# A change to a kernel

A Trainium2 kernel in raw Bass. Each change is traced through the code before it is run; then its result is given, and at the end why.

## The inputs

From the reference program:

~~~python
kernel_name = 'mk_gnn_ffn_d4_gnn_r64_d198d8'
~~~

The reference program's inputs, by name, type and shape:

~~~text
x: float32 [128, 768]
src: int32 [4224]
dst: int32 [4224]
edge_weight: float32 [4224]
L0_gnn_W1: float32 [768, 6144]
L0_gnn_a_src1: float32 [8, 768]
L0_gnn_a_dst1: float32 [8, 768]
L0_gnn_b1: float32 [6144]
L0_gnn_W2: float32 [6144, 768]
L0_gnn_a_src2: float32 [1, 768]
L0_gnn_a_dst2: float32 [1, 768]
L0_gnn_b2: float32 [768]
L0_ffn_v_w: float32 [768]
L0_ffn_v_b: float32 []
L0_ffn_gate_w: float32 [768, 8]
L0_ffn_gate_b: float32 [8]
L0_ffn_w1: float32 [8, 768, 48]
L0_ffn_b1: float32 [8, 48]
L0_ffn_w2: float32 [8, 48, 768]
L0_ffn_b2: float32 [8, 768]
L0_ffn_out_w: float32 [2, 768]
L0_ffn_out_b: float32 [768]
L0_ffn_bk_scale: float32 [768]
L1_gnn_W: float32 [768, 768]
L1_gnn_b: float32 [768]
L1_ffn_Wg: float32 [768, 4]
L1_ffn_bg: float32 [4]
L1_ffn_Wge: float32 [4, 768, 8]
L1_ffn_bge: float32 [4, 8]
L1_ffn_W1: float32 [32, 768, 48]
L1_ffn_b1: float32 [32, 48]
L1_ffn_W2: float32 [32, 48, 768]
L1_ffn_b2: float32 [32, 768]
L2_gnn_Wd: float32 [768, 24]
L2_gnn_bd: float32 [24]
L2_gnn_Wu: float32 [24, 768]
L2_gnn_bu: float32 [768]
L2_gnn_W1: float32 [768, 256]
L2_gnn_b1: float32 [256]
L2_gnn_W2: float32 [256, 768]
L2_gnn_b2: float32 [768]
L2_ffn_w_in: float32 [64, 768]
L2_ffn_g_in: float32 [768]
L2_ffn_w_out: float32 [768, 32]
L2_ffn_g_out: float32 [32]
L3_gnn_W1: float32 [768, 768]
L3_gnn_b1: float32 [768]
L3_gnn_W2: float32 [768, 768]
L3_gnn_b2: float32 [768]
L3_ffn_wq: float32 [768, 768]
L3_ffn_bq: float32 [768]
L3_ffn_wk: float32 [768, 768]
L3_ffn_bk: float32 [768]
L3_ffn_wv: float32 [768, 768]
L3_ffn_bv: float32 [768]
L3_ffn_wo: float32 [768, 768]
L3_ffn_bo: float32 [768]
L3_ffn_ln1_g: float32 [768]
L3_ffn_ln1_b: float32 [768]
L3_ffn_ln2_g: float32 [768]
L3_ffn_ln2_b: float32 [768]
L3_ffn_fc1_w: float32 [48, 768]
L3_ffn_fc1_b: float32 [48]
L3_ffn_fc2_w: float32 [768, 48]
L3_ffn_fc2_b: float32 [768]
L3_ffn_r_ln_g: float32 [768]
L3_ffn_r_ln_b: float32 [768]
L3_ffn_r_in_w: float32 [512, 768]
L3_ffn_r_in_b: float32 [512]
L3_ffn_r_o1_w: float32 [512, 1024]
L3_ffn_r_o1_b: float32 [512]
L3_ffn_r_o2_w: float32 [256, 512]
L3_ffn_r_o2_b: float32 [256]
L3_ffn_r_o3_w: float32 [4, 256]
L3_ffn_r_o3_b: float32 [4]
L3_ffn_lra_down: float32 [3, 256, 768]
L3_ffn_lra_up: float32 [3, 768, 256]
~~~

## The kernel

This version passes the check below. Parts that the changes do not touch are left out, as marked.

~~~python
import concourse.bass as bass
from concourse import mybir
from contextlib import ExitStack
F32 = mybir.dt.float32
BF16 = mybir.dt.bfloat16
I32 = mybir.dt.int32
ALU = mybir.AluOpType
ACT = mybir.ActivationFunctionType
AX = mybir.AxisListType
P = 128
D = 768
C = D // P
UNIT = C * D
SLOTS = 8
EDGES = 4224
EC = EDGES // P
HEADS1 = 8
WIN = 512
# ... lines 19 to 26 left out
G1N, E1N = 4, 8
H0 = E0 * F0
H1N = G1N * E1N * F0
DOWN = 24
HID2 = 256
BIT = 32
RHD = 512
AH, AD = 12, 64
# ... lines 35 to 40 stand in the diff
for _name, _n in (("gat_b1", 48), ("bq", 6), ("bk", 6), ("ln1_g", 6), ("ln1_b", 6), ("r_ln_g", 6),
                  ("r_ln_b", 6), ("ln2_g", 6), ("ln2_b", 6), ("r_in_b", 4), ("r_o1_b", 4), ("r_o2_b", 2)):
# ... lines 43 to 47 left out
for _name, _n in (("l0_b1", H0), ("l2_b1", HID2), ("l0_gate", E0 + 1), ("l1_gate", G1N + G1N * E1N),
                  ("g_out", BIT), ("r_o3_b", 4)):
    ROWS[_name] = (_at, _at + _n)
    _at += _n
NROWS = _at
# ... lines 53 to 59 stand in the diff
    [("l2_w1", 0, P, C * HID2), ("l2_w2", 1536, P, 2 * D), ("l2_win", 3072, P, C * 2 * BIT),
     ("l2_wd", 3456, P, C * DOWN), ("l2_wu", 3600, DOWN + 1, D)],
    [("l3_w1", 0, P, UNIT)],
    [("l3_w2", 0, P, UNIT)],
    [("r_in", 0, P, C * RHD), ("r_o2", 3072, P, 4 * RHD // 2), ("r_o3", 4096, P, 8)],
    [("wq", 0, P, UNIT)],
    [("r_o1", 0, P, 8 * RHD), ("fc1", 8 * RHD, P, C * MLP)],
# ... lines 67 to 73 stand in the diff
(U_L0, U_L1, U_L1W1A, U_L1W1B, U_L1W2A, U_L1W2B, U_L2, U_L3A, U_L3B, U_RIN, U_Q, U_RO1, U_K, U_V,
 U_O, U_DOWN, U_UP) = range(len(UNITS))
def build(nc, a, out):
    ctx = ExitStack()
    with ctx:
        def sb(name, shape, dt=F32):
# ... lines 80 to 86 stand in the diff
        xT = sb("xT", [P, C, P])
        g1 = sb("g1", [P, D])
        g2 = sb("g2", [P, D])
        g3 = sb("g3", [P, D])
        g4 = sb("g4", [P, D])
        h1 = sb("h1", [P, 2 * D])
        h2 = sb("h2", [P, 2 * D])
        avec = sb("avec", [P, 2 * D])
        row0 = sb("row0", [P, D])
        row1 = sb("row1", [P, D])
# ... lines 97 to 111 left out
        rstd = sb("rstd", [P, 1])
        mhalf2 = sb("mhalf2", [P, 2])
# ... lines 114 to 120 stand in the diff
        desc = sb("desc", [P, E1N])
        comb = sb("comb", [P, 44])
# ... lines 123 to 126 left out
        zT = sb("zT", [P, P])
        idx = sb("idx", [P, 2, EC], I32)
# ... lines 129 to 131 left out
        ps = ctx.enter_context(nc.psum_tensor("ps", [P, 8 * WIN], F32))
        def bank(n, w=WIN, off=0, rows_=P):
            return ps[0:rows_, n * WIN + off:n * WIN + off + w]
        def head_psum(par):
            return ps[:, 0:D] if par == 0 else ps[:, WIN + 256:WIN + 256 + D]
        def score_ps(at):
            return ps[:, at * P:(at + 1) * P] if at < 10 else ps[:, (at + 2) * P:(at + 3) * P]
# ... lines 139 to 157 stand in the diff
                S[name] = sem(name)
            return S[name]
        for name in ("x_in w1_second_in w1_first0_in w1_first1_in w1_first2_in w1_first3_in w1_first4_in cols_in graph_in small_in avec_in w1_in0 w1_in1 w2_in0 w2_in1 w2_used hprod "
# ... lines 161 to 164 left out
        for n in range(SLOTS):
            s(f"slot{n}_in")
        landed, filled = [], [0] * SLOTS
        for u, parts in enumerate(UNITS):
            slot = (FIRST_SLOT + u) % SLOTS
            filled[slot] += 16 * len(parts)
            landed.append((slot, filled[slot]))
        released = [("l0_weights_used", 1), ("rows_ps", 6), ("hid_mm", 3), ("hid_mm", 5), ("w2a_used", 1),
                    ("rows_ps", 8), ("rows_ps", 10), ("early_ps", 5), ("rows_ps", 14)]
        def unit(u, name, rearr=None, **kw):
# ... lines 175 to 181 stand in the diff
            slot, value = landed[u]
            eng.wait_ge(S[f"slot{slot}_in"], value)
        cell_at = {}
        def cell(name, n=1):
            if name not in cell_at:
                cell_at[name] = sum(w for _, w in cell_at.values()), n
            lo, w = cell_at[name]
            assert w == n and lo + n <= 128
# ... lines 190 to 195 stand in the diff
        lower, upper = slice(0, MLP + 1), slice(64, 64 + MLP + 1)
        woT, wo_mid = h1[:, 512:512 + C * BIT], h1[0:2 * BIT, D:D + EVEN]
# ... lines 198 to 201 left out
        def node_psum(n):
            return bank(6 + n, EVEN, 128 * n)
        def early_T(c):
            return bank((4, 5, 0)[c // 2], P, c % 2 * P)
        def bits_T(n, w=D // 4, off=0):
# ... lines 207 to 212 stand in the diff
        wuT, up_first = attnT[:].rearrange("p a b -> p (a b)")[:, 0:C * (DOWN + 1)], att[0:DOWN + 1].rearrange("p a b -> p (a b)")
        def col(name, i=None, n=1):
            lo, hi = COLS[name]
            return cols[:, lo:hi] if i is None else cols[:, lo + i:lo + i + n]
        def row(name):
            lo, hi = ROWS[name]
            return rows[:, lo:hi]
# ... lines 220 to 227 left out
        def first_chunk(c):
            return f"w1_first{c}_in" if c < C - 1 else "w1_in0"
# ... lines 230 to 233 left out
        def _(sp):
            def load_avec(h):
                wait(sp, "alpha_ready", h)
                sp.dma_start(avec[:], a["gat_a"][bass.ds(h, 1), :].broadcast_to([P, 2 * D])).then_inc(S["avec_in"], 16)
# ... lines 238 to 249 stand in the diff
                load_avec(h)
                load_w2(h - 1, 1 - par)
# ... lines 252 to 267 stand in the diff
            load_w2(6, 0)
            sp.wait_ge(S["hprod"], 7)
# ... lines 270 to 272 left out
            for u in (U_L1, U_L1W1A, U_L1W1B, U_L2, U_L1W2A, U_L1W2B, *range(U_L3A, len(UNITS))):
                if u == U_L1:
                    sp.wait_ge(S["hprod"], 8)
                if u == U_L1W1A:
                    sp.wait_ge(S["w2_used"], 7)
                if u == U_L1W1B:
                    sp.wait_ge(S["hprod"], 9)
                if u == U_L2:
                    sp.wait_ge(s("edges_summed"), 1)
                if u >= SLOTS:
                    sp.wait_ge(s(released[u - SLOTS][0]), released[u - SLOTS][1])
                if u - SLOTS == U_L2:
                    sp.wait_ge(s("w_quantised"), 1)
                load_unit(u)
            for n, (lo, hi) in enumerate(HALVES):
                sp.wait_ge(s("result_ready"), n + 1)
                sp.dma_start(out[:, lo:hi], xb[:, lo:hi]).then_inc(S["out_done"], 16)
            sp.wait_ge(S["out_done"], 32)
        @block.gpsimd
        def _(pool):
            def link(ins):
                chained(pool, "pool_step", ins)
            def inverse_root(k, root=rstd[:], of=var[:], half=mhalf):
                pool.wait_ge(s("var_ready"), k)
                pool.tensor_tensor(root, of, half, ALU.pow).then_inc(s("rstd_ready"), 1)
# ... lines 298 to 307 left out
            pool.tensor_copy(iotab, iotai).then_inc(s("constants"), 1)
            pool.memset(ones[:], 1.0).then_inc(s("constants"), 1)
            pool.memset(zT[:], 1.0).then_inc(s("constants"), 1)
# ... lines 311 to 333 left out
            pool.wait_ge(S["small_in"], SMALL)
# ... lines 335 to 353 left out
            pool.memset(lin[:, E0 + 1:E0 + 7], -BIG).then_inc(s("bk_const"), 1)
# ... lines 355 to 358 left out
            pool.dma_start(g1[0:G1N * E1N, :], a["l1_b2"]).then_inc(s("in_b2"), 16)
# ... lines 360 to 363 left out
            pool.dma_start(g4[0:BIT, :], a["l2_wout"]).then_inc(s("in_wout"), 16)
# ... lines 365 to 370 left out
            pool.wait_ge(s("hid_ready"), 5)
# ... lines 372 to 380 left out
            pool.dma_start(row0[upper, EVEN:D], a["fc2"][:, EVEN:D]).then_inc(s("in_fc2"), 16)
# ... lines 382 to 388 left out
        def _(act):
            def copy(dst, src):
                return nc.scalar.activation(dst, src, ACT.Copy)
            def link(ins):
                chained(act, "act_step", ins)
# ... lines 394 to 405 left out
            def head_rows(h, par):
# ... lines 407 to 410 left out
                copy(h1[:, par * D:(par + 1) * D], head_psum(par)).then_inc(S["h_rows"], 1)
# ... lines 412 to 437 left out
            act.dma_start(row0[:], broadcast_row(a["gat_b2"], D)).then_inc(S["small_in"], 16)
# ... lines 439 to 445 stand in the diff
                step(h, h % 2)
            step(7, 1, last=True)
            act.wait_ge(s("gat2_first"), 1)
            copy(h1[:, 0:WIN], bank(4)).then_inc(s("gat2_rows"), 1)
# ... lines 450 to 459 left out
            act.wait_ge(s("hid_ready"), 1)
            nc.scalar.activation(h1[:, 0:H0], h1[:, 0:H0], ACT.Gelu_apprx_tanh).then_inc(s("gelued"), 1)
            act.wait_ge(s("hid_ps"), 1)
            copy(h1[:, H0:2 * H0], ps[:, 4 * WIN:4 * WIN + H0]).then_inc(s("hidT"), 1)
# ... lines 464 to 473 left out
            nc.scalar.activation(tk[:, 3, 0:G1N], tk[:, 3, 0:G1N], ACT.Exp).then_inc(s("top_exped"), 1)
            def hidden_gelu(g):
                act.wait_ge(s("hid_ready"), g + 2)
                nc.scalar.activation(h1[:, g * H0:(g + 1) * H0], h1[:, g * H0:(g + 1) * H0], ACT.Gelu) \
                    .then_inc(s("gelued"), 1)
            def hidden_T(g):
                act.wait_ge(s("hid_ps"), g + 2)
                copy(h2[:, g * H0:(g + 1) * H0], bank(4 + g % 2, H0)).then_inc(s("hidT"), 1)
# ... lines 482 to 489 left out
            act.wait_ge(s("early_ps"), 1)
# ... lines 491 to 496 left out
            act.wait_ge(s("early_ps"), 2)
# ... lines 498 to 501 left out
            act.wait_ge(s("mlp_ps"), 1)
            copy(fold_row, bank(7, MLP, 0, 2)).then_inc(s("mlp_copied"), 1)
# ... lines 504 to 507 left out
            for lo, hi in ((0, D // 2), (D // 2, D)):
                nc.scalar.activation(xn[:, lo:hi], x[:, lo:hi], ACT.Identity, bias=mv[:, 0:1], scale=-1.0) \
                    .then_inc(s("early_copied"), 1)
            for n, signal in enumerate(("T_outer_ready", "T_inner_ready", "T_outer_ready")):
                act.wait_ge(s("T_ps"), 16 + n)
                nc.scalar.activation(xT[:, 2 * n:2 * n + 2, :], bank((4, 5, 0)[n], 2 * P).rearrange("p (c n) -> p c n", n=P),
                                     ACT.Copy, scale=-1.0).then_inc(s(signal), 1)
            act.wait_ge(s("mlp_ps"), 2)
            copy(fold_rows, bank(1, 2 * MLP, P)).then_inc(s("mlp_copied"), 1)
# ... lines 517 to 520 left out
            nc.scalar.activation(gate, bit_psum(BIT, BIT), ACT.Silu, scale=cell("unit_in")).then_inc(s("gated"), 1)
            act.wait_ge(s("bits_ps"), 4)
            copy(zT[0:2 * BIT, :], bank(5, P, 0, 2 * BIT)).then_inc(s("early_copied"), 1)
            for n in range(2):
                act.wait_ge(s("early_ps"), 4 + n)
                copy(g1[:, n * EVEN:(n + 1) * EVEN], even(2, n)).then_inc(s("early_copied"), 1)
# ... lines 527 to 534 stand in the diff
            affine_T("zhatT_ps", xT[:].rearrange("p c n -> p (c n)"), "r_ln", "xrT")
            act.wait_ge(s("xb_ready"), 4)
            act.wait_ge(s("mlp_ps"), 4)
            for part in (lower, upper):
                copy(row1[part, 0:EVEN], ps[part, 2 * WIN:2 * WIN + EVEN]).then_inc(s("mlp_copied"), 1)
            affine_T("zhatT_ps", g1, "ln1", "xaT")
            for f in range(4):
                act.wait_ge(s("rin_ps"), f + 1)
                nc.scalar.activation(h1[:, f * P:(f + 1) * P], bank(f % 2, P), ACT.Gelu, bias=col("r_in_b", f)) \
                    .then_inc(s("eT_ready"), 1)
            act.wait_ge(s("mean_ps"), 1)
            nc.scalar.activation(mean_rows, bank(0), ACT.Copy, scale=1.0 / BIT).then_inc(s("mean_copied"), 1)
            for f in range(4):
                act.wait_ge(s("ro1_ps"), f + 1)
                nc.scalar.activation(h1[:, 512 + f * P:512 + (f + 1) * P], bank(6 + f % 2, P), ACT.Gelu,
                                     bias=col("r_o1_b", f)).then_inc(s("h1T_ready"), 1)
            for f in range(2):
                act.wait_ge(s("ro2_ps"), f + 1)
                nc.scalar.activation(h1[:, 1024 + f * P:1024 + (f + 1) * P], bank(f % 2, P), ACT.Gelu,
                                     bias=col("r_o2_b", f)).then_inc(s("h2T_ready"), 1)
            for h in range(AH):
# ... lines 556 to 559 left out
                nc.scalar.activation(h1[:, h * P:(h + 1) * P], score_ps(h), ACT.Exp,
                                     bias=cell("s_negmax", AH)[:, h:h + 1], scale=AD ** -0.5,
# ... lines 562 to 565 left out
            for n in (0, 2):
                act.wait_ge(s("oT_ps"), n + 1)
                copy(xT[:, 2 * n:2 * n + 2, :], bank(n, 2 * P).rearrange("p (c n) -> p c n", n=P)) \
                    .then_inc(s("o_outer_ready"), 1)
            nc.scalar.activation(cell("scrap"), mhalf[:], ACT.Gelu)
            for n in (0, 2):
                act.wait_ge(s("T_ps"), 22 + n)
                copy(xT[:, 2 * n:2 * n + 2, :], bank((6, 7, 4)[n], 2 * P).rearrange("p (c n) -> p c n", n=P)) \
                    .then_inc(s("T_outer_ready"), 1)
            act.wait_ge(s("mlp_rows"), 1)
            nc.scalar.activation(fold_rows[:, 0:MLP], fold_rows[:, MLP:2 * MLP], ACT.Gelu).then_inc(s("mlp_copied"), 1)
            act.wait_ge(s("mlp_ps"), 6)
            copy(zT[:], bank(5, P, 2 * P)).then_inc(s("mlp_copied"), 1)
# ... lines 579 to 585 stand in the diff
        def _(dve):
            def link(ins):
                chained(dve, "dve_step", ins)
# ... lines 589 to 613 left out
            def scaled(dst, product, bias):
                return nc.vector.scalar_tensor_tensor(out=dst, in0=product, scalar=rstd[:], in1=bias, op0=ALU.mult,
                                                      op1=ALU.add)
# ... lines 617 to 713 left out
            def weigh_edges(n):
                for at in range(20 * n, min(20 * n + 20, 3 * EC)):
                    e, k = at // 3, at % 3
                    last_ = nc.vector.tensor_scalar(oh_src[:, 1 + k, e, :], iotab, idxb[:, 1, e:e + 1], ewb[:, k, e:e + 1],
                                                    ALU.is_equal, ALU.mult)
                last_.then_inc(s("ew_rows"), 1)
# ... lines 720 to 734 left out
            dve.wait_ge(S["small_in"], SMALL)
# ... lines 736 to 748 left out
            nc.vector.tensor_copy(h1[:, WIN:D], bank(5, D - WIN)).then_inc(S["h_rows"], 1)
            wait(dve, "alpha_ready", 9)
            head_softmax(8, 0)
            def add_residual(k, at, base, worth_each=None):
                for n, (lo, hi) in enumerate(HALVES):
                    dve.wait_ge(s("rows_ps"), 2 * k - 1 + n)
                    part = ps[:, at + lo:at + hi]
# ... lines 756 to 835 left out
            dve.wait_ge(s("gate_ps"), 1)
# ... lines 837 to 844 left out
            def best_two():
                link(nc.vector.max(best, lin[:, 0:E0]))
                nc.vector.tensor_scalar(weight, lin[:, 0:E0], best[:, 0:1], None, ALU.subtract).then_inc(s("top_shifted"), 1)
                nc.vector.tensor_scalar(level, lin[:, E0:E0 + 1], 1.0, -5.0, ALU.min, ALU.max).then_inc(S["dve_step"], 1)
# ... lines 849 to 858 left out
            def expert_inputs():
                dve.wait_ge(s("hid_mm"), 1)
                scaled(h1[:, 0:H0], bank(0, H0), row("l0_b1")).then_inc(s("hid_ready"), 1)
# ... lines 862 to 920 left out
            part_T(4)
# ... lines 922 to 930 stand in the diff
            pick_first(3, lin[:, 0:G1N], 1, G1N)
            pick_second(lin[:, 0:G1N], 1, G1N)
            top_shares(3, comb[:, 32:36], 1, G1N)
            nc.vector.tensor_tensor(grouped(comb[:, 0:NG], G1N, E1N), grouped(comb[:, 0:NG], G1N, E1N),
                                    wide(comb[:, 32:36], G1N, E1N), ALU.mult).then_inc(s("comb_ready"), 1)
            dve.wait_ge(s("comb_ready"), 2)
# ... lines 937 to 943 stand in the diff
                nc.vector.tensor_tensor(v, v, wide(comb[:, E0 * g:E0 * g + E0], E0, F0), ALU.mult) \
# ... lines 945 to 957 left out
            w_in = unit(U_L2, "l2_win")
# ... lines 959 to 1003 left out
            largest, scale, square = cell("act_max"), cell("act_scale"), cell("square")
# ... lines 1005 to 1011 left out
            def integers(dst, tmp, n, parts):
# ... lines 1013 to 1017 left out
                for k, (lo, hi) in enumerate(cuts):
                    dve.wait_ge(S["dve_step"], used["dve_step"] - parts + k + 1)
# ... lines 1020 to 1056 left out
            nc.vector.tensor_scalar(adj_scaled[:], adj1T[:], rstd[:], None, ALU.mult).then_inc(s("adj_scaled"), 1)
            dve.wait_ge(s("early_ps"), 6)
            nc.vector.tensor_scalar(xn[:, 0:EVEN], node_psum(0), 0.0, None, ALU.max).then_inc(s("node_rows"), 1)
# ... lines 1060 to 1082 left out
            biased_T(g2[:], 2 * WIN, col("bq")).then_inc(s("q_ready"), 1)
            dve.wait_ge(s("k_ps"), 1)
            biased_T(g3[:], 4 * WIN, col("bk")).then_inc(s("k_ready"), 1)
            dve.wait_ge(s("ro3_ps"), 1)
            lg, bit, nbit, sel = cell("router_logits", 4), cell("bits", 2), cell("not_bits", 2), cell("selected", 3)
# ... lines 1088 to 1133 left out
            nc.vector.tensor_copy(xT[:, 2:4, :], bank(7, 2 * P).rearrange("p (c n) -> p c n", n=P)) \
# ... lines 1135 to 1137 left out
            link(nc.vector.tensor_scalar(shift, mv[:, 0:1], rstd[:], -1.0, ALU.mult, ALU.mult))
            dve.wait_ge(s("mlp_copied"), 2)
# ... lines 1140 to 1146 stand in the diff
            dve.wait_ge(s("mlp_copied"), 6)
            nc.vector.tensor_scalar(mlp.rearrange("p (a b) -> p a b", b=64)[:, :, 0:MLP],
# ... lines 1149 to 1158 stand in the diff
                link(nc.vector.tensor_tensor(xb[:, n * EVEN:(n + 1) * EVEN], even(0, n), xb[:, n * EVEN:(n + 1) * EVEN],
                                             ALU.add))
# ... lines 1161 to 1165 left out
        def _(pe):
# ... lines 1167 to 1199 left out
            def wait_T(k, c):
                if c in (0, 4):
                    pe.wait_ge(s("T_outer_ready"), 2 * k - 1 + c // 4)
                if c == 2:
                    pe.wait_ge(s("T_inner_ready"), k)
            def turn_fc2():
                pe.wait_ge(s("in_fc2"), 32)
                pe.wait_ge(s("mlp_copied"), 2)
                for c in range(C):
                    last_ = tr(bank(7, MLP + 1, c * (MLP + 1)), row0[lower, c * P:(c + 1) * P],
                               ident[0:MLP + 1, 0:MLP + 1])
                last_.then_inc(s("mlp_ps"), 1)
            def product(k, u, name, at, signal, between=None):
                wait_unit(pe, u)
                w = unit(u, name, "p (c n) -> p c n", c=C)
                for lo, hi in HALVES:
                    if between is not None and lo > 0:
                        between()
                    for c in range(C):
                        if lo == 0:
                            wait_T(k, c)
                        last = mm(ps[:, at + lo:at + hi], xT[:, c, :], w[:, c, lo:hi], start=(c == 0), stop=(c == C - 1))
                    last.then_inc(s(signal), 1)
            def head_product(n, par, in_value, after_first=None, halfway=None):
                if n == 1:
                    pe.wait_ge(S["w1_second_in"], 16)
                else:
# ... lines 1227 to 1233 stand in the diff
                    if lo != parts[0][0]:
                        if after_first is not None:
                            after_first()
                        wait(pe, "h_rows", n)
                    for c in range(C):
                        if c == 3 and lo == parts[0][0] and halfway is not None:
                            halfway()
                        if n == 1 and c == 3 and lo == parts[0][0]:
                            pe.wait_ge(S["w1_in1"], in_value)
                        if n == 1 and c == 4 and lo == parts[0][0]:
                            score_row(0, 0)
                        if n == 1 and c == 3 and lo == parts[1][0]:
                            turn_attention(0)
                        last = mm(ps[:, at + lo:at + hi], xT[:, c, :], w[:, c, lo:hi], start=(c == 0), stop=(c == C - 1))
# ... lines 1248 to 1258 left out
            def aggregate_head(h, par):
# ... lines 1260 to 1262 left out
                for c in range(C):
                    last = mm(ps[:, 6 * WIN + c * P:6 * WIN + (c + 1) * P], h1[:, par * D + c * P:par * D + (c + 1) * P],
                              attnT[:, par, :], start=True, stop=True)
                last.then_inc(S["agg_ready"], 1)
            def head_second(n, par, in_value, chunks=range(C)):
# ... lines 1268 to 1274 stand in the diff
                                  w[:, c, lo:hi], start=(n == 0 and c == 0), stop=False)
                return last
# ... lines 1277 to 1286 left out
                aggregate_head(h, par)
                head_second(h - 1, 1 - par, w2_value).then_inc(S["w2_used"], 1)
# ... lines 1289 to 1295 stand in the diff
                for lo, hi in HALVES:
                    last = mm(ps[:, lo:hi], xT[:, c, :], w[:, c, lo:hi], start=(c == 0), stop=(c == C - 1))
            last.then_inc(S["hprod"], 1)
            def count_edges():
                pe.wait_ge(s("onehots"), 2)
                for e in range(EC):
                    last_ = mm(bank(3, P), oh_dst[:, e, :], oh_src[:, 0, e, :], start=(e == 0), stop=(e == EC - 1))
                last_.then_inc(s("counted"), 1)
# ... lines 1304 to 1317 left out
            head_second(6, 0, 64, range(4, C)).then_inc(S["w2_used"], 1)
            pe.wait_ge(s("ew_rows"), 5)
# ... lines 1320 to 1326 stand in the diff
                              start=False, stop=(c == C - 1))
                last.then_inc(s(signal), 1)
# ... lines 1329 to 1337 left out
            for lo, hi in HALVES:
                mm(ps[:, lo:hi], attnT[:, 0, :], h1[:, lo:hi], start=False, stop=True).then_inc(s("rows_ps"), 1)
# ... lines 1340 to 1351 left out
            last.then_inc(s("gate_ps"), 1)
# ... lines 1353 to 1365 left out
            hidden_first(5).then_inc(s("hid_mm"), 1)
# ... lines 1367 to 1397 left out
            w = unit(U_L2, "l2_w1", "p (c n) -> p c n", c=C)
# ... lines 1399 to 1406 left out
            product(3, U_L1, "l1_w", 0, "rows_ps")
            turn_adjacency(1, adj2T)
# ... lines 1409 to 1426 stand in the diff
                if g >= 2:
                    pe.wait_ge(s("hidT"), g)
                for c in range(3):
                    last_ = tr(bank(4 + g % 2, P, c * P), h1[:, g * H0 + c * P:g * H0 + (c + 1) * P], ident)
                last_.then_inc(s("hid_ps"), 1)
            def hidden_out(g, halves=HALVES):
# ... lines 1433 to 1435 left out
                weights = unit(u, name, "p (c n) -> p c n", c=C)
                for lo, hi in halves:
                    for c in range(3):
                        last_ = mm(ps[:, lo:hi], h2[:, g * H0 + c * P:g * H0 + (c + 1) * P],
                                   weights[:, 3 * (g % 2) + c, lo:hi], start=False, stop=(g == 3 and c == 2))
# ... lines 1441 to 1456 stand in the diff
            pe.wait_ge(s("constants"), 4)
            mm(bank(7, 1, P), ones[:], cell("w_abs", 2)[:, 0:1], start=True, stop=True)
# ... lines 1459 to 1461 left out
            turn_hidden(3)
# ... lines 1463 to 1467 left out
            last.then_inc(s("early_ps"), 1)
# ... lines 1469 to 1472 left out
            w = unit(U_L3A, "l3_w1", "p (c n) -> p c n", c=C)
            quarter = D // 4
            for c in range(C):
                for t in range(4):
                    last = mm(ps[t * BIT:(t + 1) * BIT, 3 * WIN:3 * WIN + quarter], woT[:, c * BIT:(c + 1) * BIT],
                              w[:, c, t * quarter:(t + 1) * quarter], start=(c == 0), stop=(c == C - 1),
                              tile_position=(0, t * BIT))
            last.then_inc(s("early_ps"), 1)
# ... lines 1481 to 1493 left out
            mm(bank(0, HID2), zT[0:DOWN + 1, :], up_first, start=False, stop=True).then_inc(s("l2_ps"), 1)
            pe.wait_ge(s("adj_ready"), 2)
            wait_unit(pe, U_RO1)
            def fold_mean(chunks):
                for c in chunks:
                    lo = COLS["ln2_g"][0] + c
                    last_ = mm(bank(7, MLP, 0, 2), cols[:, lo:lo + C + 1:C], fc1w[:, c, :], start=(c == 0), stop=(c == C - 1))
# ... lines 1501 to 1505 left out
            fold_mean(range(3, C)).then_inc(s("mlp_ps"), 1)
# ... lines 1507 to 1529 left out
            mm(bank(1, MLP, P + MLP), bias1[0:MLP, 1:2].broadcast_to([MLP, P]), ident[0:MLP, 0:MLP], start=False,
               stop=True).then_inc(s("mlp_ps"), 1)
# ... lines 1532 to 1538 left out
            def early(n, chunks):
                for c in chunks:
                    if n == 0:
                        wait_T(6, c)
                    last_ = mm(even(2, n), xT[:, c, :], w[:, c, n * EVEN:(n + 1) * EVEN], start=(c == 0), stop=False)
# ... lines 1544 to 1569 left out
            def early_out(n):
                return mm(even(2, n), zT[n * BIT:(n + 1) * BIT, :], wo_mid[n * BIT:(n + 1) * BIT, :], start=False, stop=True,
                          tile_position=(n * BIT, 0))
            pe.wait_ge(s("early_copied"), 5)
            early_out(0).then_inc(s("early_ps"), 2)
            early(1, range(2, C))
            early_out(1).then_inc(s("early_ps"), 1)
            pe.wait_ge(s("adj_scaled"), 1)
            for n in range(2):
                pe.wait_ge(s("early_copied"), 6 + n)
                mm(node_psum(n), adj_scaled[:], g1[:, n * EVEN:(n + 1) * EVEN], start=False, stop=True).then_inc(s("early_ps"), 1)
# ... lines 1581 to 1586 left out
                if c % 2:
                    last.then_inc(s("T_ps"), 1)
# ... lines 1589 to 1600 stand in the diff
            def product_T(weights, first_bank, outs, operand, signal, emptied=None, ready=None):
                chunks = weights.shape[1]
                for o in range(outs):
                    if emptied is not None and o >= 2:
                        pe.wait_ge(s(emptied), o - 1)
                    to = ps[:, first_bank * WIN + o * P:first_bank * WIN + (o + 1) * P]
                    if emptied is not None:
                        to = bank(first_bank + o % 2, P)
                    for c in range(chunks):
                        if o == 0 and ready is not None:
                            ready(c)
                        last_ = mm(to, weights[:, c, o * P:(o + 1) * P], operand(c), start=(c == 0), stop=(c == chunks - 1))
                    if emptied is not None or o == outs - 1:
                        last_.then_inc(s(signal), 1)
# ... lines 1615 to 1620 left out
            join_mlp(range(4, C)).then_inc(s("mlp_ps"), 1)
# ... lines 1622 to 1664 left out
            def turn_probabilities(g):
                pe.wait_ge(s("p_ready"), g + 1)
                for h in range(4):
                    last_ = tr(bank((4, 5, 3)[g], P, h * P), h1[:, (4 * g + h) * P:(4 * g + h + 1) * P], ident)
                last_.then_inc(s("pT_ps"), 1)
# ... lines 1670 to 1686 left out
            def heads_out(c):
                for half in range(2):
                    at = POSITION[2 * c + half]
                    last_ = mm(out_at(c)[half * AD:(half + 1) * AD],
# ... lines 1691 to 1703 left out
            w = unit(U_O, "wo", "p (c n) -> p c n", c=C)
            for lo, hi in HALVES:
                for c in range(C):
# ... lines 1707 to 1710 left out
                    last = mm(ps[:, 4 * WIN + lo:4 * WIN + hi], xT[:, c, :], w[:, c, lo:hi], start=(c == 0), stop=(c == C - 1))
                last.then_inc(s("wo_ps"), 1)
            for c in range(C):
                if c % 4 == 0:
                    pe.wait_ge(s("h_res"), 1 + c // 4)
# ... lines 1716 to 1737 stand in the diff
                   tile_position=(64 * n, 0)).then_inc(s("mlp_ps"), 1)
            for c in range(C):
                name, value = (("rank_lower", 1), ("rank_lower", 1), ("rank_lower", 2), ("rank_upper", 1), ("rank_upper", 2),
                               ("rank_upper", 2))[c]
                pe.wait_ge(s(name), value)
                last = tr(T_at(c), g4[:, c * P:(c + 1) * P], ident)
# ... lines 1744 to 1749 left out
def lay_out(np, i):
    a = {"x": i["x"], "edge_weight": i["edge_weight"].reshape(P, EC)}
    a["src"], a["dst"] = i["src"].reshape(P, EC), i["dst"].reshape(P, EC)
    a["gat_w1"] = i["L0_gnn_W1"].reshape(C, P, HEADS1, D).transpose(2, 1, 0, 3).reshape(HEADS1, P, UNIT)
    a["gat_w2"] = i["L0_gnn_W2"].reshape(HEADS1, C, P, D).transpose(0, 2, 1, 3).reshape(HEADS1, P, UNIT)
# ... lines 1755 to 1809 left out
~~~

## The check

Each version is built for the chip and then run in the instruction-level simulator with its race detector on. The run must end, and the outputs must be finite and agree with the reference within bounds. A version can fail by a data race, a semaphore race, a deadlock, NaN or inf, wrong values, a read of memory that it has not written, or a refusal by the build. The simulator fills memory that was never written with NaN and refuses most reads of bytes that still belong to an earlier tile. The race detector takes semaphore waits and drains, with what follows from them, as order. Queue order serves between TensorE's matmuls and transposes, except in the row-tile case below; on another engine it does not order a compute instruction's write after an earlier compute instruction's read, whatever the distance. It also counts as data races, when nothing orders them, two engines on one PSUM bank and 32-partition quadrant, reads included; two matmuls from different row tiles of one tiling mode into one bank and quadrant; and two Pool instructions in which different Q7 cores both read or both write the same 16 partitions, the cores being counted from each operand's start partition. A wait on an engine's compute instruction covers its earlier compute instructions. Most reads of SBUF or PSUM bytes last written under another tensor's name are refused, padding included.

## Change 1, to the kernel above

~~~diff
--- before.py
+++ after.py
@@ -35,6 +35,13 @@
 MLP = 48
 HALVES = ((0, WIN), (WIN, D))
 EVEN = D // 2
+N36 = G1N + G1N * E1N
+SLOT_AT, RING = [], 0
+for _k in range(SLOTS):
+    SLOT_AT.append(RING)
+    RING += UNIT + {2: C * N36, 7: C * MLP}.get(_k, 0)
+SHARED = {"gatew1": (0, N36), "l1f_w1a": (N36, N36 + D), "down": (MLP, MLP + D)}
+LOWER = ((0, 0, 256), (1, 256, EVEN))
 POSITION = [0, 4, 1, 5, 2, 6, 3, 7, 8, 10, 9, 11]
 COLS = {}
 _at = 0
@@ -53,7 +60,7 @@
 UNITS = [
     [("l0_w1", 0, P, C * H0), ("l0_w2", C * H0, P, 3 * D)],
     [("l1_w", 0, P, UNIT)],
-    [("l1f_w1a", 0, P, UNIT)],
+    [("l1f_w1a", 0, P, C * (N36 + D)), ("gatew1", 0, P, C * (N36 + D))],
     [("l1f_w1b", 0, P, UNIT)],
     [("l1f_w2a", 0, P, UNIT)],
     [("l1f_w2b", 0, P, UNIT)],
@@ -67,7 +74,7 @@
     [("wk", 0, P, UNIT)],
     [("wv", 0, P, UNIT)],
     [("wo", 0, P, UNIT)],
-    [("down", 0, P, UNIT)],
+    [("down", 0, P, C * (MLP + D))],
     [("up", 0, P, UNIT)],
 ]
 FIRST_SLOT = 0
@@ -80,7 +87,7 @@
             return ctx.enter_context(nc.sbuf_tensor(name, shape, dt))
         def sem(name):
             return ctx.enter_context(nc.semaphore(name))
-        ring = sb("ring", [P, SLOTS, UNIT])
+        ring = sb("ring", [P, RING])
         x = sb("x", [P, D])
         xb = sb("xb", [P, D])
         xn = sb("xn", [P, D])
@@ -114,7 +121,6 @@
         mhalf = mhalf2[:, 0:1]
         ones = sb("ones", [P, P])
         gatew = sb("gatew", [P, C * (E0 + 1)])
-        gatew1 = sb("gatew1", [P, C * (G1N + G1N * E1N)])
         lin = sb("lin", [P, 40])
         tk = sb("tk", [P, 5, 32])
         tks = sb("tks", [P, 2, 4])
@@ -139,19 +145,21 @@
         def hat_at(c):
             return bank(4 + c // 2, P, c % 2 * P) if c < 5 else bank(7, P)
         ident = shiftm[:, P:2 * P]
-        scratch = ring[:, 4:8, :].rearrange("p s n -> p (s n)").bitcast(BF16)
+        def slot_part(k, lo=0, hi=UNIT, parts=P):
+            return ring[0:parts, SLOT_AT[k] + lo:SLOT_AT[k] + hi]
+        scratch = slot_part(4, 0, 4 * UNIT).bitcast(BF16)
         n1h = EC * P
         oh_dst = scratch[:, 0:n1h].rearrange("p (e n) -> p e n", n=P)
         oh_src = scratch[:, n1h:5 * n1h].rearrange("p (k e n) -> p k e n", k=4, n=P)
         iotab = scratch[:, 5 * n1h:5 * n1h + P]
-        iotai = ring[:, 7, UNIT - P:UNIT].bitcast(I32)
+        iotai = slot_part(7, UNIT - P, UNIT).bitcast(I32)
         state = h2[:, 384:416]
         prod = h2[:, 512:672]
         w_in_q = g2[:, 256:448].bitcast(BF16)
         w_out_q = g3[0:BIT, 256:640].bitcast(BF16)
         bits = h2[:, 0:384].bitcast(BF16)
         bitsT = h2[:, 384:768].bitcast(BF16)
-        SMALL = 16 * 7
+        SMALL = 16 * 6
         S = {}
         def s(name):
             if name not in S:
@@ -175,7 +183,7 @@
             slot = landed[u][0]
             for part, c0, parts, n in UNITS[u]:
                 if part == name:
-                    v = ring[0:parts, slot, c0:c0 + n]
+                    v = slot_part(slot, c0, c0 + n, parts)
                     return v.rearrange(rearr, **kw) if rearr else v
             raise KeyError(name)
         def wait_unit(eng, u):
@@ -190,6 +198,8 @@
             return cells[:, lo:lo + n]
         twice, both_var, both_root = cell("twice"), cell("both_var", 2), cell("both_root", 2)
         fc1w = unit(U_RO1, "fc1", "p (c n) -> p c n", c=C)
+        fc1_down = unit(U_DOWN, "down", "p (c n) -> p c n", c=C)
+        down = fc1_down[:, :, MLP:MLP + D]
         fold_row = tk[0:2].rearrange("p a b -> p (a b)")[:, 0:MLP]
         fold_rows, mlp = att[:, 0, 0:2 * MLP], att[:, 1, :]
         fc2T = h1[:, 0:C * (MLP + 1)]
@@ -207,6 +217,8 @@
             return bank(4 + n, w, off)
         def bit_psum(n, off=0):
             return bank(1, n, off)
+        def rank_psum(n):
+            return bank((7, 3)[n], EVEN)
         def even(at, n):
             return bank(at + n, EVEN)
         adj_scaled = adj2T
@@ -238,12 +250,12 @@
             def load_w1(h, par):
                 if h >= 2:
                     sp.wait_ge(S["hprod"], h - 1)
-                sp.dma_start(ring[:, par, :], a["gat_w1"][bass.ds(h, 1)].rearrange("o p n -> (o p) n")) \
+                sp.dma_start(slot_part(par), a["gat_w1"][bass.ds(h, 1)].rearrange("o p n -> (o p) n")) \
                     .then_inc(S[f"w1_in{par}"], 16)
             def load_w2(h, par):
                 if h >= 2:
                     sp.wait_ge(S["w2_used"], h - 1)
-                sp.dma_start(ring[:, 2 + par, :], a["gat_w2"][bass.ds(h, 1)].rearrange("o p n -> (o p) n")) \
+                sp.dma_start(slot_part(2 + par), a["gat_w2"][bass.ds(h, 1)].rearrange("o p n -> (o p) n")) \
                     .then_inc(S[f"w2_in{par}"], 16)
             def load_step(h, par):
                 load_w1(h + 1, 1 - par)
@@ -252,16 +264,21 @@
             def load_unit(u):
                 slot = landed[u][0]
                 for name, c0, parts, n in UNITS[u]:
-                    sp.dma_start(ring[0:parts, slot, c0:c0 + n], a[name]).then_inc(S[f"slot{slot}_in"], 16)
+                    to, of = slot_part(slot, c0, c0 + n, parts), a[name]
+                    if name in SHARED:
+                        lo, hi = SHARED[name]
+                        to = to.rearrange("p (c n) -> p c n", c=C)[:, :, lo:hi]
+                        of = of.rearrange("p (c n) -> p c n", c=C)
+                    sp.dma_start(to, of).then_inc(S[f"slot{slot}_in"], 16)
             sp.dma_start(x[:], a["x"]).then_inc(S["x_in"], 16)
             w1_0 = a["gat_w1"][0:1].rearrange("o p n -> (o p) n")
             for c in range(C):
-                sp.dma_start(ring[:, 0, c * D:(c + 1) * D], w1_0[:, c * D:(c + 1) * D]).then_inc(S[first_chunk(c)], 16)
+                sp.dma_start(slot_part(0, c * D, (c + 1) * D), w1_0[:, c * D:(c + 1) * D]).then_inc(S[first_chunk(c)], 16)
             half = UNIT // 2
             w1_1 = a["gat_w1"][1:2].rearrange("o p n -> (o p) n")
-            sp.dma_start(ring[:, 1, 0:half], w1_1[:, 0:half]).then_inc(S["w1_second_in"], 16)
+            sp.dma_start(slot_part(1, 0, half), w1_1[:, 0:half]).then_inc(S["w1_second_in"], 16)
             load_avec(0)
-            sp.dma_start(ring[:, 1, half:UNIT], w1_1[:, half:UNIT]).then_inc(S["w1_in1"], 16)
+            sp.dma_start(slot_part(1, half, UNIT), w1_1[:, half:UNIT]).then_inc(S["w1_in1"], 16)
             for h in range(1, 7):
                 load_step(h, h % 2)
             load_avec(7)
@@ -439,7 +456,6 @@
             act.dma_start(row1[:], broadcast_row(a["l1_b"], D)).then_inc(S["small_in"], 16)
             act.dma_start(rows[:], broadcast_row(a["rows"], NROWS)).then_inc(S["small_in"], 16)
             act.dma_start(gatew[:], a["gatew"]).then_inc(S["small_in"], 16)
-            act.dma_start(gatew1[:], a["gatew1"]).then_inc(S["small_in"], 16)
             act.dma_start(bias1[0:DOWN, 0:1], a["bd"]).then_inc(S["small_in"], 16)
             act.dma_start(bias1[0:MLP, 1:2], a["fc1_b"]).then_inc(S["small_in"], 16)
             for h in range(2, 7):
@@ -527,8 +543,9 @@
             act.wait_ge(s("early_ps"), 7)
             nc.scalar.activation(xn[:, EVEN:D], node_psum(1), ACT.Relu).then_inc(s("early_copied"), 1)
             part_T(7)
+            act.wait_ge(s("early_ps"), 5)
             for c in range(C):
-                nc.scalar.activation(fc1w[:, c, :], fc1w[:, c, :], ACT.Copy, scale=col("ln2_g", c))
+                nc.scalar.activation(fc1_down[:, c, 0:MLP], fc1w[:, c, :], ACT.Copy, scale=col("ln2_g", c))
             act.wait_ge(s("mlp_ps"), 3)
             copy(fc2T, bank(7, C * (MLP + 1))).then_inc(s("mlp_copied"), 1)
             nc.scalar.activation(cell("scrap"), mhalf[:], ACT.Gelu)
@@ -579,7 +596,7 @@
             sel = cell("selected", 3)
             act.wait_ge(s("rank_ps"), 2)
             for k, lo, hi in ((1, EVEN, 512), (2, 512, D)):
-                nc.scalar.activation(g4[:, lo:hi], even(2, 1)[:, lo - EVEN:hi - EVEN], ACT.Copy, scale=sel[:, k:k + 1]) \
+                nc.scalar.activation(g4[:, lo:hi], rank_psum(1)[:, lo - EVEN:hi - EVEN], ACT.Copy, scale=sel[:, k:k + 1]) \
                     .then_inc(s("rank_upper"), 1)
             part_T(9)
         @block.vector
@@ -922,9 +939,9 @@
             whole_adjacency(1, adj2T)
             dve.wait_ge(s("constants"), 6)
             NG = G1N * E1N
-            dve.wait_ge(s("gate_ps"), 2)
+            dve.wait_ge(s("hid_mm"), 2)
             dve.wait_ge(s("rstd_ready"), 4)
-            link(scaled(lin[:, 0:G1N + NG], bank(7, G1N + NG), row("l1_gate")))
+            link(scaled(lin[:, 0:G1N + NG], bank(0, G1N + NG), row("l1_gate")))
             pick_first(2, lin[:, G1N:G1N + NG], G1N, E1N)
             pick_second(lin[:, G1N:G1N + NG], G1N, E1N)
             top_shares(2, comb[:, 0:NG], G1N, E1N)
@@ -937,7 +954,7 @@
             dve.wait_ge(s("in_l1_b1"), 16)
             def hidden_bias(g):
                 dve.wait_ge(s("hid_mm"), g + 2)
-                scaled(h1[:, g * H0:(g + 1) * H0], bank(g, H0), avec[:, g * H0:(g + 1) * H0]).then_inc(s("hid_ready"), 1)
+                scaled(h1[:, g * H0:(g + 1) * H0], bank(g, H0, N36 if g == 0 else 0), avec[:, g * H0:(g + 1) * H0]).then_inc(s("hid_ready"), 1)
             def hidden_scale(g):
                 dve.wait_ge(s("gelued"), g + 2)
                 v = grouped(h1[:, g * H0:(g + 1) * H0], E0, F0)
@@ -1140,7 +1157,7 @@
             link(nc.vector.scalar_tensor_tensor(out=fold_rows[:, MLP:2 * MLP], in0=fold_rows[:, 0:MLP], scalar=shift,
                                                 in1=fold_rows[:, MLP:2 * MLP], op0=ALU.mult, op1=ALU.add))
             dve.wait_ge(s("mlp_ps"), 5)
-            nc.vector.scalar_tensor_tensor(out=fold_rows[:, MLP:2 * MLP], in0=bank(5, MLP), scalar=rstd[:],
+            nc.vector.scalar_tensor_tensor(out=fold_rows[:, MLP:2 * MLP], in0=bank(2, MLP), scalar=rstd[:],
                                            in1=fold_rows[:, MLP:2 * MLP], op0=ALU.mult, op1=ALU.add) \
                 .then_inc(s("mlp_rows"), 1)
             link(nc.vector.tensor_copy(mlp, bit[:, 1:2].broadcast_to([P, P])))
@@ -1149,10 +1166,12 @@
                                     fold_rows[:, 0:MLP].unsqueeze(1).broadcast_to([P, 2, MLP]), bit[:, 1:2], None, ALU.mult) \
                 .then_inc(s("mlp_rows"), 1)
             link(nc.vector.tensor_tensor(xb[:], x[:], g1[:], ALU.add))
+            for k, lo, hi in LOWER:
+                link(nc.vector.tensor_scalar(g4[:, lo:hi], bank(2, EVEN, MLP)[:, lo:hi], sel[:, k:k + 1], None, ALU.mult))
             dve.wait_ge(s("rank_ps"), 1)
-            for k, lo, hi in ((0, 0, 256), (1, 256, EVEN)):
-                nc.vector.tensor_scalar(g4[:, lo:hi], even(2, 0)[:, lo:hi], sel[:, k:k + 1], None, ALU.mult) \
-                    .then_inc(s("rank_lower"), 1)
+            for k, lo, hi in LOWER:
+                nc.vector.scalar_tensor_tensor(out=g4[:, lo:hi], in0=rank_psum(0)[:, lo:hi], scalar=sel[:, k:k + 1],
+                                               in1=g4[:, lo:hi], op0=ALU.mult, op1=ALU.add).then_inc(s("rank_lower"), 1)
             part_T(9)
             for n in range(2):
                 dve.wait_ge(s("mlp_ps"), 7 + n)
@@ -1227,7 +1246,7 @@
                     pe.wait_ge(S[f"w1_in{par}"], in_value)
                 if n >= 2:
                     pe.wait_ge(S["h_rows"], n - 1)
-                w = ring[:, par, :].rearrange("p (c n) -> p c n", c=C)
+                w = slot_part(par).rearrange("p (c n) -> p c n", c=C)
                 at = 0 if par == 0 else WIN + 256
                 parts = ((0, WIN), (WIN, D)) if par == 0 else ((256, D), (0, 256))
                 for lo, hi in parts:
@@ -1268,7 +1287,7 @@
                 if 0 in chunks:
                     pe.wait_ge(S[f"w2_in{par}"], in_value)
                     wait(pe, "elu_ready", n + 1)
-                w = ring[:, 2 + par, :].rearrange("p (c n) -> p c n", c=C)
+                w = slot_part(2 + par).rearrange("p (c n) -> p c n", c=C)
                 for c in chunks:
                     for lo, hi in HALVES:
                         last = mm(ps[:, 4 * WIN + lo:4 * WIN + hi], h2[:, par * D + c * P:par * D + (c + 1) * P],
@@ -1289,7 +1308,7 @@
             pe.wait_ge(s("constants"), 1)
             stay_warm(10)
             transpose_rows(xn, "xn_ready", in_halves(1))
-            w = ring[:, 0, :].rearrange("p (c n) -> p c n", c=C)
+            w = slot_part(0).rearrange("p (c n) -> p c n", c=C)
             for c in range(C):
                 wait_T(1, c)
                 pe.wait_ge(S[first_chunk(c)], 16)
@@ -1320,7 +1339,7 @@
             sum_edges(range(0, 6))
             pe.wait_ge(S["w2_in1"], 64)
             wait(pe, "elu_ready", 8)
-            w = ring[:, 3, :].rearrange("p (c n) -> p c n", c=C)
+            w = slot_part(3).rearrange("p (c n) -> p c n", c=C)
             for (lo, hi), signal in zip(HALVES, ("gat2_first", "hprod")):
                 for c in range(C):
                     last = mm(ps[:, 4 * WIN + lo:4 * WIN + hi], h2[:, D + c * P:D + (c + 1) * P], w[:, c, lo:hi],
@@ -1409,18 +1428,15 @@
             warm_until(5, "var_ready", 4)
             stay_warm(1)
             transpose_rows(xn, "xn_ready", in_halves(4))
-            n36 = G1N + G1N * E1N
-            for c in range(C):
-                wait_T(4, c)
-                last = mm(bank(7, n36), xT[:, c, :], gatew1[:, c * n36:(c + 1) * n36], start=(c == 0), stop=(c == C - 1))
-            last.then_inc(s("gate_ps"), 1)
             def hidden(g):
                 u, name = ((U_L1W1A, "l1f_w1a"), (U_L1W1B, "l1f_w1b"))[g // 2]
                 wait_unit(pe, u)
                 weights = unit(u, name, "p (c n) -> p c n", c=C)
-                lo = (g % 2) * H0
+                lo, hi = ((0, N36 + H0), (N36 + H0, N36 + D), (0, H0), (H0, D))[g]
                 for c in range(C):
-                    last_ = mm(bank(g, H0), xT[:, c, :], weights[:, c, lo:lo + H0], start=(c == 0), stop=(c == C - 1))
+                    if g == 0:
+                        wait_T(4, c)
+                    last_ = mm(bank(g, hi - lo), xT[:, c, :], weights[:, c, lo:hi], start=(c == 0), stop=(c == C - 1))
                 last_.then_inc(s("hid_mm"), 1)
             def turn_hidden(g):
                 pe.wait_ge(s("hid_scaled"), g + 2)
@@ -1441,16 +1457,16 @@
                 return last_
             hidden(0)
             hidden(1)
+            hidden(2)
             pe.wait_ge(s("comb_ready"), 2)
             tr(bank(7, P, 0, 32), comb[:, 0:32], ident).then_inc(s("combT_ps"), 1)
-            hidden(2)
+            hidden(3)
             turn_hidden(0)
-            hidden(3)
-            turn_hidden(1)
             pe.wait_ge(s("combT_ready"), 2)
             pe.wait_ge(s("in_b2"), 16)
             for lo, hi in HALVES:
                 mm(ps[:, lo:hi], combT[0:32, :], g1[0:32, lo:hi], start=True, stop=False)
+            turn_hidden(1)
             hidden_out(0)
             turn_hidden(2)
             pe.wait_ge(s("wsum_ready"), 2)
@@ -1589,12 +1605,11 @@
             product(7, U_L3B, "l3_w2", 0, "rows_ps", between=turn_fc2)
             wait_unit(pe, U_DOWN)
             pe.wait_ge(s("mlp_copied"), 3)
-            w = unit(U_DOWN, "down", "p (c n) -> p c n", c=C)
             def join_mlp(chunks):
                 for c in chunks:
                     for n, part in enumerate((lower, upper)):
                         last_ = mm(ps[part, 2 * WIN:2 * WIN + EVEN], fc2T[:, c * (MLP + 1):(c + 1) * (MLP + 1)],
-                                   w[:, c, n * EVEN:(n + 1) * EVEN], start=(c == 0), stop=(c == C - 1),
+                                   down[:, c, n * EVEN:(n + 1) * EVEN], start=(c == 0), stop=(c == C - 1),
                                    tile_position=(0, 64 * n))
                 return last_
             join_mlp(range(0, 4))
@@ -1716,22 +1731,20 @@
                 last = tr(bank((6, 7, 4)[c // 2], P, c % 2 * P), g1[:, c * P:(c + 1) * P], ident)
                 if c % 2:
                     last.then_inc(s("T_ps"), 1)
-            w = unit(U_DOWN, "down", "p (c n) -> p c n", c=C)
             for n in range(2):
                 for c in range(C):
                     if n == 0:
                         wait_T(8, c)
-                    if n == 0 and c == 4:
-                        for k in range(C):
-                            last = mm(bank(5, MLP), xT[:, k, :], fc1w[:, k, :], start=(k == 0), stop=(k == C - 1))
-                        last.then_inc(s("mlp_ps"), 1)
                     if n == 1 and c == 4:
                         pe.wait_ge(s("mlp_rows"), 2)
                         tr(bank(5, P, 2 * P), mlp, ident).then_inc(s("mlp_ps"), 1)
-                    mm(even(2, n), xT[:, c, :], w[:, c, n * EVEN:(n + 1) * EVEN], start=(c == 0), stop=False)
+                    lo, hi = ((0, MLP + EVEN), (MLP + EVEN, MLP + D))[n]
+                    last = mm(bank(2 + n, hi - lo), xT[:, c, :], fc1_down[:, c, lo:hi], start=(c == 0), stop=(n == 0 and c == C - 1))
+                if n == 0:
+                    last.then_inc(s("mlp_ps"), 1)
             pe.wait_ge(s("mlp_copied"), 7)
             for n, part in enumerate((lower, upper)):
-                mm(even(2, n), zT[part, :], row1[part, 0:EVEN], start=False, stop=True, tile_position=(64 * n, 0)) \
+                mm(rank_psum(n), zT[part, :], row1[part, 0:EVEN], start=(n == 0), stop=True, tile_position=(64 * n, 0)) \
                     .then_inc(s("rank_ps"), 1)
             for n, part in enumerate((lower, upper)):
                 mm(even(0, n), zT[part, :], row0[part, n * EVEN:(n + 1) * EVEN], start=True, stop=True,
~~~

### Trace

1. Inventory, in diff order.
- Constants: `N36` = 36, `SLOT_AT`, `RING`, `SHARED`, `LOWER`.
- `UNITS`: unit 2 gets `l1f_w1a` and `gatew1`, both spanning C*804; `down` spans C*816.
- `ring` becomes flat. The `gatew1` tile goes. `slot_part` serves `scratch` and `iotai`. `SMALL` is 16*6.
- `unit`, `fc1_down`, `down` and `rank_psum` (banks 7 and 3) are new or changed.
- SP loads use `slot_part`, with interleaved destinations for `SHARED`.
- ACT: one DMA removed; the scaled fc1 goes to `fc1_down`; `rank_psum(1)` is read.
- DVE: gates come from bank 0 on `hid_mm` 2; `hidden_bias(0)` is at offset 36; the MLP input is in bank 2; the lower rank takes two passes.
- PE: gate loop removed, `hidden` widened, order changed, final product widened.

2. Ring arithmetic. UNIT = 6*768 = 4608. `SLOT_AT` is 0, 4608, 9216, 14040, 18648, 23256, 27864, 32472, and `RING` is 37368. Unit 2 sits in slot 2, size 4824 = 6*804. Unit 15 (`U_DOWN`) is in slot 15 % 8 = 7, size 4896 = 6*816. Does `scratch` still see contiguous memory? Slots 4 to 7 start UNIT apart, so `slot_part(4, 0, 4 * UNIT)` covers 18648 to 37080, inside the tensor. `iotai` ends at 37080, above the bf16 part in use, which ends at element 21248 of 36864. Both fit.

3. Space. The ring grows by 504 floats, 2016 bytes, and `gatew1` frees 864: net +1152 bytes per partition. Printed large tensors: ring 149472, x/xb/xn 9216, xT 3072, g1 to g4 12288, h1/h2/avec 18432, row0/row1 6144, together 198624 of about 212992. Several declarations are left out, so the total cannot be formed. A small risk stays open.

4. Loads. For `l1f_w1a`, `to` is [P,6,804] cut to 36:804, 768 wide; the source is 4608/6 = 768. `gatew1` is 0:36 against 216/6 = 36. `down` is 48:816, 768. The shapes match and the last dimension is contiguous. Are the two DMAs into slot 2 a race? Their columns are disjoint. `landed` for unit 2 is 32, both full increments; `U_Q` then gives 48. Partition stepping is only in dim 0, as the Trainium skill's SBUF page demands.

5. Slot reuse. Unit 10 (`U_Q`) waits for `hid_mm` 3. The increments are hidden_first 1, hidden(0) 2, hidden(1) 3, so the gate and both w1a halves are read. Unit 11 waits for 5, hidden(3). Unit 2's load follows `w2_used` 7, which frees slot 2 of head 6; its 216 extra floats have no other user. `small_in` now has six increments: row0, row1, rows, gatew and two into bias1. `SMALL` = 96 agrees.

6. Gates. hidden(0) runs `bank(0, 420)`, c = 0..5, start at c = 0, within 512 columns. hidden(1) takes 420:804, 384 wide. hidden(2) and (3) take the halves of w1b. DVE reads `bank(0, 36)` after `hid_mm` 2, then `bank(0, H0, 36)`. The removed `gate_ps` increment was the second; its only printed waiter at 2 is replaced, and the wait for 1 remains. `wait_T(4, c)` moved into hidden(0).

7. Is bank 2 free for hidden(2), now ahead of the `comb_ready` wait? The copies of the transposes are covered by `wait_T(4, c)`. DVE's `whole_adjacency(1, adj2T)` comes after `part_T(4)`; if it read bank 2, nothing printed would order it. The bank of `turn_adjacency` is left out. The only printed count bank is `bank(3, P)`, and hidden(3), which takes bank 3, still follows `comb_ready` 2. This point cannot be settled from the printed lines.

8. The moved `turn_hidden(1)`. Banks 0 and 1 are overwritten by `mm(ps[:, lo:hi], combT...)`. Previously `hid_scaled` 3 preceded that, so bias(1)'s read of bank 1 was over. Now PE has `hid_scaled` 2, i.e. scale(0) on DVE, plus `combT_ready` 2. Bank 0 is safe: scale(0) follows gelu, which follows `hid_ready` 2. Bank 1 needs bias(1) to precede scale(0), or the combT copy, on DVE. Those calls are in left-out lines. A wait on an engine's compute instruction covers its earlier compute instructions, so the natural order bias(0), bias(1), scale(0) closes it. Likewise a hang needs the combT copy to stand behind `hidden_T(1)`; no printed line says so. Both remain possible, not shown.

9. Banks 4 and 5 for `turn_hidden`: g = 0, 1 take 4 and 5, and g >= 2 waits for `hidT`. Unchanged. The comb transpose in bank 7 no longer shares it with gates.

10. Scaled fc1. ACT writes `fc1_down[:, c, 0:MLP]`, slot 7, ring bytes formerly holding `l3_w1`. Could PE still read them? `early_out(0)` adds 2 to reach 4 and `early_out(1)` gives 5, after `early(1, ...)`. ACT has waited for 7 and again for 5. The `down` DMA waits for `early_ps` 5 and writes only 48:816 of each chunk, so it is disjoint from 0:48. PE reads after `wait_unit(pe, U_DOWN)` and `mlp_copied` 3, an ACT instruction behind the scaling. The unscaled `fc1w` was used by fold_mean (`mlp_ps` 1); the only printed user of the scaled one is the final product. Every byte of `fc1_down` gets a writer: 6*48 by ACT, 6*768 by DMA.

11. Final product. n = 0: `bank(2, 432)`, columns 0:432, start at c = 0, stop at c = 5, then `mlp_ps` 5. n = 1: `bank(3, 384)`, columns 432:816; at c = 4 the wait for `mlp_rows` 2. DVE reaches it from `mlp_ps` 5 through ACT's Gelu (`mlp_copied` 6), neither of which needs n = 1. Then tr gives `mlp_ps` 6, and ACT gives `mlp_copied` 7. No cycle.

12. Rank. n = 0 writes bank 7 with start=True; n = 1 accumulates into bank 3, whose bits were set by n = 1's c loop. The two row tiles use different banks. Is bank 7 free? Its last printed content is T(8)'s middle pair, copied by DVE and covered by `wait_T(8, 2)`.

13. Lower half on DVE. `bank(2, EVEN, MLP)` is columns 48:432, exactly the down product. g4 gets down*sel, and then `rank_psum(0)*sel + g4`, which equals the old (down + rank)*sel. `link` orders the read after write. Each instruction has one PSUM tensor input, as the Trainium skill's PSUM page requires. g4 is now written earlier, after `mlp_ps` 5; PE's older readers precede that increment.

14. Transposes of g4 into `T_at(c)`, whose definition is left out. c = 0, 1 wait for `rank_lower` 1 while DVE may read bank 7's second piece; c = 2 waits for 2. A `T_at(0)` in bank 7 would collide with that read, and the printed maps for `T_ps` put the first pair in bank 4 or 6. ACT reads bank 3 after `rank_ps` 2, with `even(0, n)` in banks 0 and 1.

15. Weighing. Shapes, counts, slots and arithmetic all close. The riskiest new access is the combT product into bank 1 ahead of `turn_hidden(1)`; the wait for `hid_scaled` 2 closes it if DVE issues bias(1) before scale(0), in lines not printed. Next come bank 2 in hidden(2) and the space total. No printed line shows a failure, so a pass is forecast, with a bank race as the main alternative.

Verdict before the run: it passes the check (chance of passing: 75 in 100).

### Result

The version passed the check.

## Why change 1 passed

A near version failed with a data race:

~~~text
PsumBankConflict: PSUM bank conflict (core 0): DVE READ(ps) and the earlier PE WRITE(ps) both use PSUM bank 2, partitions 0-31, and nothing orders them: the earlier instruction is PE instruction #860 and engine DVE is only synchronized with PE instructions through #859.
Prior Instruction I-2603 :  PE Matmult out=[dt.float32@ps_set+1072:[[4096, 128], [1, 384]]] in=[dt.float32@ring_set+36600:[[37368, 128], [1, 384]], dt.float32@xT_set+640:[[768, 128], [1, 128]]] start_tensor_calc=False stop_tensor_calc=False tile_size=(128, 128) tile_position=(0, 0) 
[cut]
~~~

From that version to this one (the hunks that bear on the fault; one other is left out):

~~~diff
--- before.py
+++ after.py
@@ -218,5 +219,5 @@
             return bank(1, n, off)
         def rank_psum(n):
-            return bank(2 + n, EVEN, MLP if n == 0 else 0)
+            return bank((7, 3)[n], EVEN)
         def even(at, n):
             return bank(at + n, EVEN)
@@ -1166,8 +1167,10 @@
                 .then_inc(s("mlp_rows"), 1)
             link(nc.vector.tensor_tensor(xb[:], x[:], g1[:], ALU.add))
+            for k, lo, hi in LOWER:
+                link(nc.vector.tensor_scalar(g4[:, lo:hi], bank(2, EVEN, MLP)[:, lo:hi], sel[:, k:k + 1], None, ALU.mult))
             dve.wait_ge(s("rank_ps"), 1)
-            for k, lo, hi in ((0, 0, 256), (1, 256, EVEN)):
-                nc.vector.tensor_scalar(g4[:, lo:hi], rank_psum(0)[:, lo:hi], sel[:, k:k + 1], None, ALU.mult) \
-                    .then_inc(s("rank_lower"), 1)
+            for k, lo, hi in LOWER:
+                nc.vector.scalar_tensor_tensor(out=g4[:, lo:hi], in0=rank_psum(0)[:, lo:hi], scalar=sel[:, k:k + 1],
+                                               in1=g4[:, lo:hi], op0=ALU.mult, op1=ALU.add).then_inc(s("rank_lower"), 1)
             part_T(9)
             for n in range(2):
@@ -1737,11 +1740,10 @@
                         tr(bank(5, P, 2 * P), mlp, ident).then_inc(s("mlp_ps"), 1)
                     lo, hi = ((0, MLP + EVEN), (MLP + EVEN, MLP + D))[n]
-                    if n == 0 and c == C - 1:
-                        mm(bank(2, MLP), xT[:, c, :], fc1_down[:, c, 0:MLP], start=False, stop=True).then_inc(s("mlp_ps"), 1)
-                        lo = MLP
-                    mm(bank(2 + n, hi - lo, lo % (MLP + EVEN)), xT[:, c, :], fc1_down[:, c, lo:hi], start=(c == 0), stop=False)
+                    last = mm(bank(2 + n, hi - lo), xT[:, c, :], fc1_down[:, c, lo:hi], start=(c == 0), stop=(n == 0 and c == C - 1))
+                if n == 0:
+                    last.then_inc(s("mlp_ps"), 1)
             pe.wait_ge(s("mlp_copied"), 7)
             for n, part in enumerate((lower, upper)):
-                mm(rank_psum(n), zT[part, :], row1[part, 0:EVEN], start=False, stop=True, tile_position=(64 * n, 0)) \
+                mm(rank_psum(n), zT[part, :], row1[part, 0:EVEN], start=(n == 0), stop=True, tile_position=(64 * n, 0)) \
                     .then_inc(s("rank_ps"), 1)
             for n, part in enumerate((lower, upper)):
~~~

The place most easily broken is bank 2 in the last product. In the kernel before the change, the MLP input lay in `bank(5, MLP)`, apart from the down product in `even(2, 0)`. Now one matmul per chunk, `bank(2 + n, hi - lo)`, fills columns 0:432 with both, and DVE reads `bank(2, MLP)` after `mlp_ps` 5. That increment sits on the c = 5 matmul, PE's last printed write to bank 2. Later PE work goes to banks 3 and 5, then `rank_psum` takes banks 7 and 3. DVE can therefore take `bank(2, EVEN, MLP)` early and add bank 7 afterwards.

The near version split c = 5: the 48-column matmul raised `mlp_ps`, and the 384-column one followed in the same bank. The message names the second: `ps_set+1072` = 2*512 + 48, `ring_set+36600` = 32472 + 5*816 + 48, `xT_set+640` = chunk 5. DVE was ordered only through #859, likely the split-off MLP matmul, and the blamed DVE read is likely `bank(2, MLP)`.

The deciding rule is in the message and in the Trainium skill's PSUM page: two engines on one bank and quadrant must be ordered, whatever the columns. Keeping rank in bank 2 beside the new early DVE read would likely conflict too (not run).

On a chip. No chip run of this version is shown, and a pass in the simulator leaves that open.

The trace in hindsight. Steps 11 to 13 decide it: `mlp_ps` 5 comes after the c = 5 matmul of 432 columns, n = 1 uses bank 3, and rank uses banks 7 and 3. The trace never asked outright whether PE still writes bank 2 while DVE reads it, and step 15 ranked the combT product in bank 1 as riskiest instead. Steps 7, 8 and 14 rested on left-out lines (the bank of `turn_adjacency`, the DVE call order, `T_at`), and step 3 on an incomplete space total. The pass settles these for the build and the simulator: the ring fits, and no conflict or hang was found there.

To carry over. When two products are merged into one PSUM bank, check that the increment another engine waits for stands on the last matmul into that bank or on a later matmul, and that later accumulations go elsewhere or wait for the read.
